# A change to a kernel

A Trainium2 kernel in raw Bass. Each change is traced through the code before it is run; then its result is given, and at the end why.

## The inputs

From the reference program:

~~~python
kernel_name = 'mk_xattn_ffn_d1_seqx_r4_7ac368'
~~~

The reference program's inputs, by name, type and shape:

~~~text
x: float32 [16, 256, 256]
ctx_1024: float32 [16, 256, 256]
mask_1x1xSxS2_ik0: int32 [1, 1, 256, 256]
L0_xattn_Wq_w: float32 [256, 256]
L0_xattn_Wq_b: float32 [256]
L0_xattn_Wk_w: float32 [256, 256]
L0_xattn_Wk_b: float32 [256]
L0_xattn_Wv_w: float32 [256, 256]
L0_xattn_Wv_b: float32 [256]
L0_xattn_Wo_w: float32 [256, 256]
L0_xattn_Wo_b: float32 [256]
L0_ffn_gate_w: float32 [8, 256]
L0_ffn_experts_gate_up: float32 [8, 704, 256]
L0_ffn_experts_down: float32 [8, 256, 352]
L0_ffn_shared_gate_w: float32 [704, 256]
L0_ffn_shared_up_w: float32 [704, 256]
L0_ffn_shared_down_w: float32 [256, 704]
L0_ffn_shared_expert_gate_w: float32 [1, 256]
~~~

## The kernel

This version passes the check below. Parts that the changes do not touch are left out, as marked.

~~~python
import concourse.bass as bass
from concourse import mybir
from contextlib import ExitStack
FP32 = mybir.dt.float32
FP16 = mybir.dt.float16
BF16 = mybir.dt.bfloat16
INT32 = mybir.dt.int32
UINT32 = mybir.dt.uint32
ALU = mybir.AluOpType
ACT = mybir.ActivationFunctionType
AX = mybir.AxisListType
P = 128
D = 256
NB = 16
SEQ = 256
TOK = NB * SEQ
NT = TOK // P
TT = SEQ // P
DC = D // P
H = 16
DK = D // H
NP = H // 2
HG = 4
HP = HG // 2
NE = 8
INTER = 352
NX = NE + 2
IC = [128, 128, 96]
FW = 2 * DC * INTER + len(IC) * D
NC = len(IC)
SHARED = 2 * INTER
TAIL = SHARED - 5 * P
SUP = [(0, 2 * NC), (DC * 2 * NC * P + NC * D, 2 * NC - 1)]
SDOWN = [DC * 2 * NC * P, 2 * FW - NC * D]
UP0 = DC * INTER
DOWN0 = 2 * DC * INTER
ROWS = 48
EPS = 1e-5
MASKED = 2.0 ** 30
SCALE = DK ** -0.5
BLK = 512
NBLK = TOK // BLK
BT = BLK // P
TOPK = 2
NTILE = TOPK * TOK // P + NE - 1
REGION = TOK + P
XROWS = NE * REGION
NG = NE + 1
FILL = 6
BEFORE = 7
CHUNK = 256
STEPS = [(blk, e) for blk in range(NBLK) for e in range(2)]
SW = 2 * 2 * FW
TERMS = ((0, 0), (1, 0), (0, 1))
QUARTERS = ((0, 0), (1, 1), (0, 1), (1, 0))
def merged(n, c):
    return n % 2 == 1 and c == NC - 1
def ups(n, c):
    return (2 * NC - 1) * (n // 2) + NC * (n % 2) + c + 1
class Routing:
    pass
def block_kernel(nc, x, ctx, mask, w_in, bias_in, w_o, ffn_in, gate_in, ident_in, consts_in, tri_in, out, qk_scratch,
                 m_scratch, den_scratch, hT_dram, sw_dram, expert_rows, sorted_out):
    with ExitStack() as life:
        sb = lambda stack, n, s, t: stack.enter_context(nc.sbuf_tensor(n, s, t))
        sem = lambda n: life.enter_context(nc.semaphore(n))
# ... lines 67 to 71 left out
        moe.identh = sb(life, "identh", [P, P], FP16)
# ... lines 73 to 107 left out
        moe.ps_st = [life.enter_context(nc.psum_tensor(f"ps_st{i}", [P, 4 * SEQ], FP32)) for i in range(2)]
        moe.ps_o = life.enter_context(nc.psum_tensor("ps_o", [P, HG * SEQ], FP32))
        moe.ps_m = [life.enter_context(nc.psum_tensor(f"ps_m{i}", [P, 2 * SEQ], FP32)) for i in range(2)]
# ... lines 111 to 118 left out
        moe.ps_d = [moe.ps_o[:, 0:2 * D], moe.ps_o[:, 2 * D:4 * D], moe.ps_m[0][:, :], moe.ps_m[1][:, :]]
# ... lines 120 to 126 left out
        def carve(cols, kind, parts=P):
            width = cols if kind == FP16 else 2 * cols
            at = used[0]
            used[0] += (width + 15) // 16 * 16
            region = moe.qk[0][0:parts, :, :].rearrange("p a t -> p (a t)")[:, at:at + width]
            return region if kind == FP16 else region.bitcast(kind)
# ... lines 133 to 136 left out
        moe.after = carve(NE, INT32)
# ... lines 138 to 142 left out
def attention(nc, sb, sem, xr, fwh, fwl, ident, moe, x, ctx, mask, w_in, bias_in, w_o, ffn_in, gate_in, ident_in,
              consts_in, tri_in, qk_scratch, m_scratch, den_scratch, hT_dram, sw_dram, expert_rows):
    identh, neghalf, gh, gl = moe.identh, moe.neghalf, moe.gh, moe.gl
    ones = moe.tri[:, P:2 * P]
    with ExitStack() as here:
        t = lambda n, s, d: sb(here, n, s, d)
        WA = 3 * DC * D + HP * D
        STAGE = FW // 2
# ... lines 151 to 206 left out
        WQ, WK, WV, WO = 0, DC * D, 2 * DC * D, 3 * DC * D
# ... lines 208 to 244 left out
        ITER = NB + 5
        LATE, AWAY = 1, 2
        LAG_S, LAG_T, LAG_V = 8, 20, 21
# ... lines 248 to 258 left out
        RING = ("mt", "rt", "xt", "ct", "q", "k", "v", "ht", "o", "rk")
        def uses(i, u):
            return [(kind, b) for kind in RING for b in range(NB + 1) if when.get((kind, b)) == 8 * i + u]
        def now(kind, i, u):
            return [b for b in range(NB) if when.get((kind, b)) == 8 * i + u]
# ... lines 264 to 273 left out
        def wait_bank(eng, k):
            if use[k] // 2:
                eng.wait_ge(s_free[use[k] % 2], use[k] // 2)
        def units(i, u):
            g = 8 * i + u
            found = []
            for late in (LAG_S, LAG_T, LAG_V):
                found.append(divmod(g - late, 8) if 0 <= g - late < 8 * NB else None)
            return found
        pair, before = {}, {}
# ... lines 284 to 293 left out
        def wait_pair(eng, k):
            if before[k]:
                eng.wait_ge(s_mx if before[k][0] == "S" else s_e, before[k][1] + 1)
        halves = [(e, part) for e in [NE, NE + 1, *range(NE)] for part in range(2)]
        EXTRA, EXTRA_FROM = len(halves) - NB + 1, 5
# ... lines 299 to 305 left out
        def dividing(i, u):
            g = 8 * i + u - LAG_V - 7
            late = NB - 1
            usual = [(b, g - 8 * b) for b in range(max(0, g // 8 - 1), min(late, g // 8 + 1)) if 0 <= g - 8 * b <= 8]
            return usual + [(late, step) for n, step in enumerate((0, 1, 2, 3, 4, 6, 7)) if g == 8 * late + n]
        def sums_across(eng, b):
            eng.wait_ge(s_oc, b + 1)
            if b:
                eng.wait_ge(s_rw, 32 * b)
            for half, sums in enumerate((oj, odd)):
                eng.dma_start(den[64 * half:64 * half + 64, :],
                              sums[DK:P:32, :].rearrange("j (k c) -> j k c", k=16)).then_inc(s_dr, 16)
        def join(eng, b):
            eng.wait_ge(s_dr, 32 * (b + 1))
            for j in range(4):
                eng.dma_start(oj[32 * j + DK:32 * j + 2 * DK, :], odd[32 * j:32 * j + DK, :]).then_inc(s_join, 16)
        def shares_out(eng, b):
            eng.wait_ge(s_rc, b + 1)
            for half in range(2):
                shares = den_scratch[b, 1, :].rearrange("(j a k c) -> a j k c", a=2, j=4, k=16)[half, :, :, :]
                eng.dma_start(shares, den[64 * half:64 * half + 64, :]).then_inc(s_rw, 16)
        def shares_in(eng, b):
            eng.wait_ge(s_rw, 32 * (b + 1))
            if b:
                eng.wait_ge(s_onl, b)
            shares = den_scratch[b, 1, :].rearrange("(r c) -> r c", c=HP * SEQ)
            eng.dma_start(rb[:, :], shares.unsqueeze(1).broadcast_to([8, DK, HP * SEQ])).then_inc(s_rr, 16)
# ... lines 333 to 339 left out
        FROM, SKIP = 8 * NB + LAG_S, (143, 149, 155)
        filler = dict(zip((g for g in range(FROM, 8 * ITER) if g not in SKIP), queue))
        LAST_T = 8 * NB - 1 + LAG_T
# ... lines 343 to 346 left out
        def filled(i, u):
            return filler.get(8 * i + u)
        def down_to(n, j):
            return (ps_st[0] if n < 2 else ps_o)[:, j * D:(j + 1) * D]
        def taken(i, u, kind):
            found = filler.get(8 * i + u - 1)
            return found[1:] if found and found[0] == kind else None
# ... lines 354 to 361 left out
        ps_g, ps_u, ps_d = moe.ps_g, moe.ps_u, moe.ps_d
# ... lines 363 to 365 left out
        def _(eng):
            xv = x.rearrange("(n p) d -> p n d", p=P)
            cv = ctx.rearrange("(b t p) d -> b p t d", p=P, t=TT)
            def load_c(b):
                if b:
                    eng.wait_ge(s_ct, b)
                eng.dma_start(c32[:, :, :], cv[b, :, :, :]).then_inc(s_c, 16)
# ... lines 373 to 383 left out
            def load_x(n):
                eng.dma_start(xr[:, 4 * n:4 * n + 4, :], xv[:, 4 * n:4 * n + 4, :]).then_inc(s_x[n], 16)
# ... lines 386 to 392 left out
            def load_half(j):
                eng.wait_ge(s_awl, 3 + j)
                if j and halves[j - 1][0] >= NE:
                    e, part = halves[j - 1]
                    cols = slice(part * STAGE, (part + 1) * STAGE)
                    for n, w in enumerate((fwh, fwl)):
                        whole = slice((e - NE) * FW + cols.start, (e - NE) * FW + cols.stop)
                        eng.dma_start(sw_dram[n, :, whole], w[:, place(e), cols]).then_inc(s_sw, 16)
                e, part = halves[j]
                eng.dma_start(aw32[:, :], ffn_in[e, :, part * STAGE:(part + 1) * STAGE]).then_inc(s_fw, 16)
            for i in range(ITER):
                if i != 1:
# ... lines 405 to 479 left out
        def _(eng):
            chain = [0]
            def link(ins):
                chain[0] += 1
                ins.then_inc(s_pch, 1)
                eng.wait_ge(s_pch, chain[0])
            eng.memset(neghalf[:, :], -0.5).then_inc(s_const, 1)
            eng.wait_ge(s_const, 1)
            def power(b):
                eng.wait_ge(s_stat, b + 1)
                if b >= 2:
                    eng.wait_ge(s_xn, b - 1)
                link(eng.tensor_scalar(ve[b % 2][:, :], mv[b % 2][:, :, 1], EPS, None, ALU.add))
                eng.tensor_tensor(rstd[b % 2][:, :], ve[b % 2][:, :], neghalf[:, 0:TT], ALU.pow).then_inc(s_pow, 1)
# ... lines 494 to 508 left out
            def halves_of(j):
                e, part = halves[j]
                pieces = [slice(n * STAGE // 4, (n + 1) * STAGE // 4) for n in range(4)]
                return (e, pieces, *(w[:, place(e), part * STAGE:(part + 1) * STAGE] for w in (fwh, fwl)))
            def high_half(j):
                e, pieces, hi, _ = halves_of(j)
                eng.wait_ge(s_fw, 16 * (j + 1))
                if e == place(NE):
                    eng.wait_ge(s_sw, 16 * 8)
                for cols in pieces:
                    last = eng.tensor_copy(hi[:, cols], aw32[:, cols])
                last.then_inc(s_fwd, 1)
            def low_half(j):
                _, pieces, hi, lo = halves_of(j)
                eng.wait_ge(s_fwd, j + 1)
                for cols in pieces:
                    last = eng.tensor_tensor(lo[:, cols], aw32[:, cols], hi[:, cols], ALU.subtract)
                last.then_inc(s_awl, 1)
# ... lines 527 to 562 left out
            for b in range(ITER - 7, NB):
                eng.wait_ge(s_rh, b + 1)
                eng.wait_ge(s_rl, b + 1)
                scatter(eng, moe, b, hrow[b % 3], expert_rows)
        @block.scalar
        def _(eng):
# ... lines 569 to 595 left out
            for i in range(ITER):
                for u in range(8):
# ... lines 598 to 650 left out
                    if (i, u) == (0, 2):
# ... lines 652 to 661 left out
                        eng.activation(identb[:, :], ident[:, :], ACT.Copy).then_inc(s_idb, 1)
                        eng.activation(identh[:, :], ident[:, :], ACT.Copy).then_inc(s_idb, 1)
                    _, st, pv = units(i, u)
                    if st:
# ... lines 666 to 723 left out
        def _(eng):
            chain = [0]
            def link(ins):
                chain[0] += 1
                ins.then_inc(s_dch, 1)
                eng.wait_ge(s_dch, chain[0])
            def stats(b):
                eng.wait_ge(s_x[b // 2], 16)
                if b >= 2:
                    eng.wait_ge(s_pow, b - 1)
                for tt in range(TT):
                    last = eng.bn_stats(st6[:, tt, :], xr[:, TT * b + tt, :])
                link(last)
                for tt in range(TT):
                    last = eng.bn_aggr(mv[b % 2][:, tt, :], st6[:, tt, :])
                link(last)
                eng.nop().then_inc(s_stat, 1)
            def normalise(b):
                eng.wait_ge(s_pow, b + 1)
                link(eng.tensor_tensor(rsa[:, :], rstd[b % 2][:, :], anyq[:, :], ALU.mult))
                if b:
                    eng.wait_ge(s_xt, b)
                if b >= 6:
                    eng.wait_ge(s_rl, b - 5)
                for tt in range(TT):
                    last = eng.tensor_scalar(xn[:, tt, :], xr[:, TT * b + tt, :], mv[b % 2][:, tt, 0:1],
                                             rsa[:, tt:tt + 1], ALU.subtract, ALU.mult)
                last.then_inc(s_xn, 1)
                eng.wait_ge(s_xn, b + 1)
# ... lines 753 to 795 left out
            def combine_filler(n):
                blk, e = STEPS[n]
                for j in range(BT):
                    if j % 2 == 0:
                        eng.wait_ge(moe.f_dn, 2 * n + j // 2 + 1)
                    if j == 0 and n:
                        eng.wait_ge(moe.f_acc, 2 * n)
                    tile = xr[:, BT * blk + j, :]
                    src = down_to(n, j)
                    last = eng.scalar_tensor_tensor(tile, src, moe.wshared[:, BT * blk + j:BT * blk + j + 1], tile,
                                                    ALU.mult, ALU.add)
                    if j % 2:
                        last.then_inc(moe.f_acc, 1)
            eng.memset(bhl[:, :], 0.0).then_inc(s_ones, 1)
            stats(0)
# ... lines 811 to 937 left out
        def _(eng):
            mm = eng.matmul
            def masks(ps, plain, turned):
                for hh, c in QUARTERS:
                    rows, to = slice(64 * hh, 64 * hh + 64), slice(64 * c, 64 * c + 64)
                    bias = plain if hh == c else turned
                    mm(ps[to, 2 * hh * SEQ:2 * (hh + 1) * SEQ], identb[rows, rows],
                       bias[rows, :].unsqueeze(1).broadcast_to([64, 2, SEQ]), start=True, stop=False)
            def scores(b, n):
# ... lines 947 to 955 left out
                for pp in range(2):
                    for hh, c in QUARTERS:
                        rows = slice(64 * hh, 64 * hh + ROWS)
                        at, first = (2 * hh + pp) * SEQ, qt * P + 64 * c
                        last = mm(ps_s[64 * c:64 * c + 64, at:at + SEQ], qs[b % 3][rows, 2 * hg + pp, first:first + 64],
                                  ks[b % 3][rows, 2 * hg + pp, :], start=False, stop=pp == 1)
                last.then_inc(s_s, 1)
            def scores_t(b, n):
# ... lines 964 to 969 left out
                for pp in range(2):
                    for hh, c in QUARTERS:
                        rows = slice(64 * hh, 64 * hh + ROWS + 1)
                        at, first = (2 * hh + pp) * SEQ, kt * P + 64 * c
                        last = mm(ps_t[64 * c:64 * c + 64, at:at + SEQ], ks[b % 3][rows, 2 * hg + pp, first:first + 64],
                                  qs[b % 3][rows, 2 * hg + pp, :], start=False, stop=pp == 1)
                last.then_inc(s_st, 1)
            def values(b, hg):
# ... lines 978 to 985 left out
                for kt in range(TT):
                    for j in range(4):
                        last = mm(ps_o[32 * j:32 * j + DK + 1, hg * SEQ:(hg + 1) * SEQ], vx[b % 3][:, kt, 4 * hg + j, :],
                                  expo[(8 * b + 2 * hg + kt) % 4][:, 2 * (j % 2) + j // 2, :], start=kt == 0, stop=kt == TT - 1)
                last.then_inc(s_pv, 1)
            def transposes(kind, b, src):
                wait_bank(eng, (kind, b))
                o = bank((kind, b))
                for dc in range(DC):
                    for tt in range(TT):
                        at = dc * SEQ + tt * P
                        last = eng.transpose(o[:, at:at + P], src[:, tt, dc * P:(dc + 1) * P], ident[:, :])
                return last
            def project(kind, b, w0, srcT, ones, bias):
                wait_bank(eng, (kind, b))
                o = bank((kind, b))
                for hh in range(2):
                    oo = o[:, hh * SEQ:(hh + 1) * SEQ]
                    mm(oo, bhl[:, bias * D + hh * P:bias * D + (hh + 1) * P], ones, start=True, stop=False)
                    for dc in range(DC):
                        at = w0 + dc * D + hh * P
                        for wl, xl in TERMS:
                            w = (awh, awl)[wl]
                            last = mm(oo, w[:, at:at + P], srcT[xl][:, dc * SEQ:(dc + 1) * SEQ], start=False,
                                      stop=dc == DC - 1 and xl == 1)
                return last
            def shared_piece(i, u):
                piece = filled(i, u)
                if piece and piece[0] == "up":
# ... lines 1015 to 1022 left out
                    for half, o, s_out in ((0, ps_g[side(k)], moe.f_gd), (1, ps_u[side(k)], moe.f_ud)):
# ... lines 1024 to 1033 left out
                        if behind_down.get(k) is not None:
                            eng.wait_ge(moe.f_acc, 2 * behind_down[k] + half + 1)
                        shared_up(eng, moe, n, c, half, o).then_inc(s_out, 1)
                elif piece:
# ... lines 1038 to 1045 left out
                    else:
                        eng.wait_ge(moe.f_acc, 2 * n)
                    for j in range(BT):
                        last = shared_down(eng, moe, n, j, down_to(n, j), f_hi[n % 2], f_lo[n % 2])
# ... lines 1050 to 1052 left out
            for i in range(ITER):
                for u in range(8):
# ... lines 1055 to 1060 left out
                    for kind, b in uses(i, u):
                        if kind == "o":
                            wait_bank(eng, (kind, b))
                            eng.wait_ge(s_onl, b + 1)
                            for tt in range(TT):
                                o = bank((kind, b))[:, tt * D:(tt + 1) * D]
                                mm(o, ones, bhl[:, 3 * D:4 * D], start=True, stop=False)
                                for hg in range(HP):
                                    for wl, xl in TERMS:
                                        w = (woh, wol)[wl]
                                        last = mm(o, (onh, onl)[xl][:, hg, tt * P:(tt + 1) * P],
                                                  w[:, hg * D:(hg + 1) * D], start=False,
                                                  stop=hg == HP - 1 and xl == 1)
                            last.then_inc(s_o, 1)
                        elif kind == "ht":
# ... lines 1076 to 1121 left out
                        elif kind == "v":
# ... lines 1123 to 1125 left out
                            for tt in range(TT):
                                o = bank((kind, b))[:, tt * D:(tt + 1) * D]
                                mm(o, ones, bhl[:, 2 * D:3 * D], start=True, stop=False)
                                for dc in range(DC):
                                    for wl, xl in TERMS:
                                        w = (awh, awl)[wl]
                                        at = dc * SEQ + tt * P
                                        last = mm(o, cT[xl][:, at:at + P], w[:, WV + dc * D:WV + (dc + 1) * D],
                                                  start=False, stop=dc == DC - 1 and xl == 1)
                            last.then_inc(s_v, 1)
                    if (i, u) == (0, 2):
# ... lines 1137 to 1144 left out
                        for qt in range(TT):
                            last = mm(bank("any")[:, qt * P:(qt + 1) * P], anyq[:, qt:qt + 1].broadcast_to([P, P]), ident[:, :],
                                      start=True, stop=True)
                        last.then_inc(s_anyb, 1)
# ... lines 1149 to 1155 left out
def route(eng, link, moe, b, s_sel):
# ... lines 1157 to 1163 left out
        last = eng.max(moe.best[:, TT * b + tt, :], moe.sc[:, tt, :])
    link(last)
    for tt in range(TT):
        last = eng.max_index(moe.which[:, tt, :], moe.best[:, TT * b + tt, :], moe.sc[:, tt, :])
# ... lines 1168 to 1172 left out
    eng.tensor_tensor(moe.sel[:, b % 2, :, :], moe.chosen[:, 0, :, :], moe.chosen[:, 1, :, :], ALU.add).then_inc(s_sel, 1)
def logits(eng, link, moe, ps, s_sub):
    found = ps[:, 0:16 * TT].rearrange("p (t c) -> p t c", c=16)
    eng.tensor_copy(moe.gate[:, :], found[:, :, NE])
    link(eng.tensor_reduce(moe.top[:, :], found[:, :, 0:NE], axis=AX.X, op=ALU.max))
    eng.tensor_tensor(moe.ex[:, :, :], found[:, :, 0:NE], moe.top[:, :].unsqueeze(2).broadcast_to([P, TT, NE]),
                      ALU.subtract).then_inc(s_sub, 1)
def ranks(eng, moe, ps, b):
    below, ones = moe.tri[:, 0:P], moe.tri[:, P:2 * P]
    first, second = moe.sel[:, b % 2, 0, :], moe.sel[:, b % 2, 1, :]
    eng.matmul(ps[:, 64:72], below, first, start=True, stop=True)
    eng.matmul(ps[:, 72:80], below, second, start=True, stop=False)
    eng.matmul(ps[:, 72:80], ones, first, start=False, stop=True)
    eng.matmul(ps[:, 80:88], ones, first, start=True, stop=False)
    return eng.matmul(ps[:, 80:88], ones, second, start=False, stop=True)
def places(eng, link, moe, ps):
    link(eng.tensor_tensor(moe.place[:, :, :], ps[:, 64:80].rearrange("p (t e) -> p t e", t=TT),
                           moe.base.unsqueeze(1).broadcast_to([P, TT, NE]), ALU.add))
    link(eng.tensor_tensor(moe.base, ps[:, 80:88], moe.base, ALU.add))
def slots_of(eng, link, moe, b):
    rows = slice(TT * b, TT * b + TT)
    link(eng.tensor_tensor(moe.pick[:, :, :, :], moe.chosen[:, :, :, :],
                           moe.place[:, :, :].unsqueeze(1).broadcast_to([P, TOPK, TT, NE]), ALU.mult))
    link(eng.tensor_reduce(moe.slotf[:, :, :], moe.pick[:, :, :, :], axis=AX.X, op=ALU.add))
    eng.tensor_copy(moe.slot[:, :, rows], moe.slotf[:, :, :]).then_inc(moe.s_slot, 1)
def scatter(eng, moe, b, hrow, expert_rows):
    eng.wait_ge(moe.s_slot, b + 1)
    for tt in range(TT):
        for j in range(TOPK):
            n = TT * b + tt
            eng.indirect_dma_start(expert_rows, bass.IndirectOffsetOnAxis(moe.slot[:, j, n:n + 1], 0),
                                   hrow[:, tt, :], None).then_inc(moe.s_sc[b % 3], 16)
def exponentials(eng, moe, b):
    eng.activation(moe.ex[:, :, :], moe.ex[:, :, :], ACT.Exp).then_inc(moe.s_ex, 1)
    eng.activation(moe.wshared[:, TT * b:TT * b + TT], moe.gate[:, :], ACT.Exp, scale=-1.0).then_inc(moe.s_ex, 1)
def transpose_rows(eng, moe, ps, hrow):
    o = ps[:, :].bitcast(FP16)
    for part in range(2 * DC):
        for tt in range(TT):
            at = part * SEQ + tt * P
            last = eng.transpose(o[:, at:at + P], hrow[:, tt, part * P:(part + 1) * P], moe.identh[:, :])
    return last
def router(eng, moe, ps, hT):
    for tt in range(TT):
        for dc in range(DC):
            for wl, xl in TERMS:
                last = eng.matmul(ps[:, 16 * tt:16 * tt + NG], hT[:, xl, dc, tt * P:(tt + 1) * P],
                                  (moe.gh, moe.gl)[wl][:, dc, :], start=dc == 0 and (wl, xl) == (0, 0),
                                  stop=dc == DC - 1 and xl == 1)
    return last
def shared_weights(eng, moe, sw_dram, i):
    cols = slice(i * CHUNK, (i + 1) * CHUNK)
    part = sum(cols.start >= end for end in (SDOWN[0], SUP[1][0], SDOWN[1]))
    eng.dma_start(moe.sw[:, :, cols], sw_dram[:, :, cols].rearrange("l p w -> p l w")).then_inc(moe.f_w[part], 16)
def chunks(part):
    ends = (0, SDOWN[0], SUP[1][0], SDOWN[1], 2 * FW)
    return 16 * ((ends[part + 1] - ends[part]) // CHUNK)
def shared_rows(eng, moe, hT_dram, blk):
    if blk >= 2:
        eng.wait_ge(moe.f_gd, NC * 2 * (blk - 1))
    eng.dma_start(moe.hT[blk % 2][:, :, :, :, :].rearrange("p b l c t -> p b (l c t)"),
                  hT_dram[2 * blk:2 * blk + 2, :, :].rearrange("b p c -> p b c")).then_inc(moe.f_ht[blk % 2], 16)
def shared_gate(eng, link, moe, tiles):
    eng.wait_ge(moe.s_ex, 2 * (tiles[-1] // TT + 1))
    cols = moe.wshared[:, tiles[0]:tiles[-1] + 1]
    link(eng.tensor_scalar(cols, cols, 1.0, None, ALU.add))
    link(eng.reciprocal(cols, cols))
def shared_up(eng, moe, n, c, half, o):
    blk, e = STEPS[n]
    first, blocks = SUP[e]
    col = (blocks // 2 + c) if half else blocks - 1 if merged(n, c) else c
    for dc in range(DC):
        at = first + (dc * blocks + col) * P
        for wl, xl in TERMS:
            last = eng.matmul(o[:, :], moe.sw[:, wl, at:at + P], moe.hT[blk % 2][:, :, xl, dc, :],
                              start=dc == 0 and (wl, xl) == (0, 0), stop=dc == DC - 1 and xl == 1)
    return last
def shared_down(eng, moe, n, j, o, hh, hl):
    e = STEPS[n][1]
    for c in range(NC):
        at = SDOWN[e] + c * D
        for wl, xl in ((0, 0), (1, 0)) if merged(n, c) else TERMS:
            last = eng.matmul(o, (hh, hl)[xl][:, c, j * P:(j + 1) * P], moe.sw[:, wl, at:at + D],
                              start=c == 0 and (wl, xl) == (0, 0),
                              stop=c == NC - 1 and (wl, xl) == ((1, 0) if merged(n, c) else (0, 1)))
    return last
def ffn(nc, sb, sem, xr, fwh, fwl, ident, moe, consts_in, hT_dram, sw_dram, expert_rows, sorted_out, out):
    identh, best, wshared, slot = moe.identh, moe.best, moe.wshared, moe.slot
    if True:
        NGB = 5
        NXG, NHR, NHT, LATER = 4, 3, 4, 3
        carve = moe.carve
        consts = moe.consts
        regions = consts[:, 0:NE]
        tile_starts = consts[:, 2 * NE:2 * NE + NT]
        tile_ids = consts[:, 2 * NE + NT:2 * NE + NT + NTILE]
        zero_row, after = moe.zero_row, moe.after
        prod = carve(TOPK * NT * NE, FP32).rearrange("p (j n e) -> p j n e", j=TOPK, n=NT)
        cmp_ = carve(NE * NT, FP32)
        cross = carve(NTILE * (NE - 1), FP32, 1).rearrange("p (n e) -> p n e", n=NTILE)
        ends = [carve(NE, FP32) for i in range(2)]
        ntl = carve(NE, FP32)
        held = carve(NE, FP32)
        step_up = carve(NE, FP32)
        emapf = carve(NTILE, FP32, 1)
        emap = carve(NTILE, INT32, 1)
        rowsf = carve(NTILE, FP32, 1)
        rowmap = carve(NTILE, INT32, 1)
        norm = moe.xn[:, :, :].rearrange("p t d -> p (t d)")
        slotf, shift, packed = (norm[:, TOPK * NT * i:TOPK * NT * (i + 1)].rearrange("p (j n) -> p j n", j=TOPK) for i in range(3))
        packed = packed.bitcast(UINT32)
        flat_expo = [e[:, :, :].rearrange("p a t -> p (a t)") for e in moe.expo]
        halfs = [e.bitcast(FP16) for e in flat_expo]
        xgT = [halfs[0][:, 2 * D * i:2 * D * (i + 1)].rearrange("p (l c t) -> p l c t", l=2, c=DC) for i in range(NXG)]
        ys = [flat_expo[1][:, D * (i + 1):D * (i + 2)] for i in range(3)]
        ya = [y.rearrange("p (j d) -> p j d", j=TOPK)
              for y in (flat_expo[2][:, 0:2 * D], flat_expo[2][:, 2 * D:4 * D], flat_expo[3][:, 0:2 * D],
                        flat_expo[3][:, 2 * D:4 * D], moe.vx[0][:, 0:2 * D])]
        gs, hf, hh, hl = moe.gs, moe.hf, moe.hh, moe.hl
        ps_g, ps_u, ps_d = moe.ps_g, moe.ps_u, moe.ps_d
        wide = 2 * NC * P
        hr = [halfs[2][:, 0:wide], halfs[2][:, wide:2 * wide], halfs[3][:, 0:wide]]
        hrT = [h.rearrange("p (l c t) -> p l c t", l=2, c=NC)
               for h in (moe.awl[:, 0:wide], moe.awl[:, wide:2 * wide], moe.hl0[:, 0:wide], moe.hl0[:, wide:2 * wide])]
        f_c, f_after = moe.f_c, moe.f_after
        f_pad = sem("f_pad"); f_emap = sem("f_emap")
        f_rows = sem("f_rows")
        f_gd, f_ud, f_si, f_hf, f_hh = moe.f_gd, moe.f_ud, moe.f_si, moe.f_hf, moe.f_hh
        f_hl, f_dn, f_acc = moe.f_hl, moe.f_dn, moe.f_acc
        f_out = sem("f_out")
        f_dch = sem("f_dch")
        r_x = [sem(f"r_x{i}") for i in range(NXG)]
        r_hx = [sem(f"r_hx{i}") for i in range(NHT)]
        r_g = sem("r_g"); r_u = sem("r_u"); r_si = sem("r_si"); r_hf = sem("r_hf")
        r_hh = sem("r_hh"); r_hl = sem("r_hl"); r_y = sem("r_y"); r_ys = sem("r_ys")
        r_pad = sem("r_pad")
        r_st = [sem(f"r_st{i}") for i in range(3)]
        r_ga = [sem(f"r_ga{i}") for i in range(NGB)]
        r_add = sem("r_add")
        block = moe.block
        @block.sync
        def _(eng):
            def load(k):
                if k == 0:
                    eng.wait_ge(f_after, 2)
                    for e in range(NE):
                        end = eng.value_load(after[0:1, e:e + 1], min_val=e * REGION, max_val=e * REGION + TOK)
                        eng.dma_start(expert_rows[bass.ds(end, P), :], zero_row[:, :]).then_inc(f_pad, 16)
                    for i in range(3):
                        eng.wait_ge(moe.s_sc[i], 64 * len(range(i, NB, 3)))
                    eng.wait_ge(f_pad, 16 * NE)
                    eng.wait_ge(f_rows, 1)
                at = eng.value_load(rowmap[0:1, k:k + 1], min_val=0, max_val=XROWS - P)
                if k >= NXG:
                    eng.wait_ge(r_u, k - NXG + 1)
                eng.dma_start_transpose(xgT[k % NXG].rearrange("p l c t -> p (l c) t"),
                                        expert_rows[bass.ds(at, P), :]).then_inc(r_x[k % NXG], 16)
            def turn(k):
                eng.wait_ge(r_hl, k + 1)
                if k >= NHT:
                    eng.wait_ge(r_y, k - NHT + 1)
                eng.dma_start_transpose(hrT[k % NHT].rearrange("p l c t -> p (l c) t"), hr[k % NHR])\
                    .then_inc(r_hx[k % NHT], 16)
            for k in range(NTILE + NXG):
                if k < NTILE:
                    load(k)
                if k >= NXG:
                    turn(k - NXG)
            eng.wait_ge(moe.s_tw, 16 * NB)
            for blk in range(BEFORE // 2 + 1, NBLK):
                shared_rows(eng, moe, hT_dram, blk)
            ov = out.rearrange("(n p) d -> p n d", p=P)
            for n in range(2 * NBLK):
                eng.wait_ge(r_add, 2 * n + 2)
                eng.wait_ge(f_acc, 4 * (n // 2) + 3 + n % 2)
                eng.dma_start(ov[:, 2 * n:2 * n + 2, :], xr[:, 2 * n:2 * n + 2, :]).then_inc(f_out, 16)
            eng.wait_ge(f_out, 16 * 2 * NBLK)
        @block.gpsimd
        def _(eng):
            for k in range(NTILE):
                eng.wait_ge(r_ys, k + 1)
                eng.dma_start(sorted_out[k * P:(k + 1) * P, :], ys[k % 3][:, :]).then_inc(r_st[k % 3], 16)
            for i in range(3):
                eng.wait_ge(r_st[i], 16 * len(range(i, NTILE, 3)))
            eng.wait_ge(f_rows, 2)
            for n in range(NT):
                if n >= NGB:
                    eng.wait_ge(r_add, n - NGB + 1)
                for j in range(2):
                    eng.indirect_dma_start(ya[n % NGB][:, j, :], None, sorted_out,
                                           bass.IndirectOffsetOnAxis(packed[:, j, n:n + 1], 0)).then_inc(r_ga[n % NGB], 16)
        @block.scalar
        def _(eng):
            def shared(n):
                for c in range(NC):
                    k = NC * n + c
                    rows = slice(P - TAIL, P) if merged(n, c) else slice(0, P)
                    eng.wait_ge(f_gd, k + 1)
                    if k >= 2:
                        eng.wait_ge(f_hf, k - 1)
                    eng.activation(gs[k % 2][rows, :], ps_g[k % 2][0:TAIL if merged(n, c) else P, :], ACT.Silu).then_inc(f_si, 1)
                    eng.wait_ge(f_hf, k + 1)
                    if n >= 2:
                        eng.wait_ge(f_dn, 2 * (n - 1))
                    eng.activation(hh[n % 2][rows, c, :], hf[k % 2][rows, :], ACT.Copy).then_inc(f_hh, 1)
            for n in range(FILL, BEFORE):
                shared(n)
            for k in range(NTILE + LATER):
                if k < NTILE:
                    eng.wait_ge(r_g, k + 1)
                    if k >= 2:
                        eng.wait_ge(r_hf, k - 1)
                    else:
                        eng.wait_ge(f_hf, NC * BEFORE)
                    eng.activation(gs[k % 2][:, 0:INTER], ps_g[k % 2][:, 0:INTER], ACT.Silu).then_inc(r_si, 1)
                if 0 <= k - 1 < NTILE:
                    b = k - 1
                    eng.wait_ge(r_hf, b + 1)
                    if b >= NHR:
                        eng.wait_ge(r_hx[(b - NHR) % NHT], 16 * ((b - NHR) // NHT + 1))
                    eng.activation(hr[b % NHR][:, 0:NC * P], hf[b % 2][:, 0:NC * P], ACT.Copy).then_inc(r_hh, 1)
                if 0 <= k - LATER < NTILE:
                    b = k - LATER
                    eng.wait_ge(r_y, b + 1)
                    if b >= 3:
                        eng.wait_ge(r_st[b % 3], 16 * (b // 3))
                    eng.activation(ys[b % 3][:, :], ps_d[2 + b % 2][:, 0:D], ACT.Copy).then_inc(r_ys, 1)
            for n in range(BEFORE, len(STEPS)):
                shared(n)
        @block.vector
        def _(eng):
            chain = [0]
            def link(ins):
                chain[0] += 1
                ins.then_inc(f_dch, 1)
                eng.wait_ge(f_dch, chain[0])
            def tables():
# ... lines 1410 to 1421 left out
                link(eng.tensor_scalar(step_up[:, :], ntl[:, :], -float(P), float(REGION), ALU.mult, ALU.add))
                link(eng.tensor_tensor(cross[:, :, :], ends[at][0:1, 0:NE - 1].unsqueeze(1).broadcast_to([1, NTILE, NE - 1]),
                                       tile_ids[0:1, :].unsqueeze(2).broadcast_to([1, NTILE, NE - 1]), ALU.is_le))
                link(eng.tensor_reduce(emapf[:, :], cross[:, :, :], axis=AX.X, op=ALU.add))
                eng.tensor_copy(emap[:, :], emapf[:, :]).then_inc(f_emap, 1)
                yield
                link(eng.tensor_tensor(cross[:, :, :], cross[:, :, :],
                                       step_up[0:1, 0:NE - 1].unsqueeze(1).broadcast_to([1, NTILE, NE - 1]), ALU.mult))
                link(eng.tensor_reduce(rowsf[:, :], cross[:, :, :], axis=AX.X, op=ALU.add))
                link(eng.scalar_tensor_tensor(rowsf[:, :], tile_ids[0:1, :], float(P), rowsf[:, :], ALU.mult, ALU.add))
# ... lines 1432 to 1449 left out
            def combine(n):
                blk, e = STEPS[n]
                for j in range(BT):
                    if j % 2 == 0:
                        eng.wait_ge(f_dn, 2 * n + j // 2 + 1)
                    if j == 0 and n:
                        eng.wait_ge(f_acc, 2 * n)
                    if j == 0 and added[0] > BT * blk:
                        eng.wait_ge(r_add, min(added[0], BT * (blk + 1)))
                    tile = xr[:, BT * blk + j, :]
                    src = ps_d[2 * (n % 2) + j // 2][:, (j % 2) * D:(j % 2 + 1) * D]
                    last = eng.scalar_tensor_tensor(tile, src, wshared[:, BT * blk + j:BT * blk + j + 1], tile, ALU.mult, ALU.add)
                    if j % 2:
                        last.then_inc(f_acc, 1)
                combined[0] = n + 1
            def shared(n, also=iter(())):
                for c in range(NC):
                    k = NC * n + c
                    rows = slice(P - TAIL, P) if merged(n, c) else slice(0, P)
                    eng.wait_ge(f_si, k + 1)
                    if not merged(n, c):
                        eng.wait_ge(f_ud, ups(n, c))
                    if k >= 2:
                        eng.wait_ge(f_hl, k - 1)
                    up = ps_g if merged(n, c) else ps_u
                    eng.tensor_tensor(hf[k % 2][rows, :], up[k % 2][rows, :], gs[k % 2][rows, :], ALU.mult).then_inc(f_hf, 1)
                    eng.wait_ge(f_hh, k + 1)
                    low = hh[n % 2][0:TAIL, c, :] if merged(n, c) else hl[n % 2][:, c, :]
                    eng.tensor_tensor(low, hf[k % 2][rows, :], hh[n % 2][rows, c, :], ALU.subtract).then_inc(f_hl, 1)
                    next(also, None)
            def gathered(n):
                eng.wait_ge(r_ga[n % NGB], 32 * (n // NGB + 1))
                tile = xr[:, n, :]
                if combined[0] > 2 * (n // BT):
                    eng.wait_ge(f_acc, 2 * min(combined[0], 2 * (n // BT) + 2))
                link(eng.scalar_tensor_tensor(tile, ya[n % NGB][:, 0, :], best[:, n, 0:1], tile, ALU.mult, ALU.add))
                eng.scalar_tensor_tensor(tile, ya[n % NGB][:, 1, :], best[:, n, 1:2], tile, ALU.mult, ALU.add)\
                    .then_inc(r_add, 1)
                added[0] = n + 1
            sorting = tables()
            eng.wait_ge(moe.s_st, 8 * NB)
            next(sorting)
            shared_gate(eng, link, moe, range(2 * TT * FILL - 2 * TT, NT))
            for n in range(FILL, BEFORE):
                shared(n, sorting)
                combine(n - 1)
            combine(BEFORE - 1)
            for i in range(2):
                eng.memset(hf[i][:, INTER:3 * P], 0.0).then_inc(r_pad, 1)
            eng.wait_ge(r_pad, 2)
            for k in range(NTILE + 1):
                if k < NTILE:
                    eng.wait_ge(r_si, k + 1)
                    eng.wait_ge(r_u, k + 1)
                    if k >= 2:
                        eng.wait_ge(r_hl, k - 1)
                    eng.tensor_tensor(hf[k % 2][:, 0:INTER], ps_u[k % 2][:, 0:INTER], gs[k % 2][:, 0:INTER],
                                      ALU.mult).then_inc(r_hf, 1)
                if k % 4 == 3:
                    next(sorting, None)
                if k:
                    b = k - 1
                    eng.wait_ge(r_hh, b + 1)
                    eng.tensor_tensor(hr[b % NHR][:, NC * P:wide], hf[b % 2][:, 0:NC * P], hr[b % NHR][:, 0:NC * P],
                                      ALU.subtract).then_inc(r_hl, 1)
            for n in range(BEFORE, len(STEPS)):
                shared(n)
                if n > BEFORE:
                    combine(n - 1)
                    while added[0] < (4 * (n - BEFORE)):
                        gathered(added[0])
            combine(len(STEPS) - 1)
        @block.tensor
        def _(eng):
            mm = eng.matmul
            def up(n):
                blk, e = STEPS[n]
                if e == 0:
                    eng.wait_ge(moe.f_ht[blk % 2], 16 * (blk // 2 + 1))
                for c in range(NC):
                    k = NC * n + c
                    for half, o, s_out in ((0, ps_g[k % 2], f_gd), (1, ps_u[k % 2], f_ud)):
                        if merged(n, c) and half:
                            continue
                        if n == BEFORE and c < 2:
                            eng.wait_ge(r_hf, NTILE)
                        elif n == FILL and c < 2:
                            eng.wait_ge(f_hf, k - 1)
                        else:
                            eng.wait_ge(f_si if half == 0 and not merged(n - (c < 2), (c + 1) % NC) else f_hf, k - 1)
                        shared_up(eng, moe, n, c, half, o).then_inc(s_out, 1)
            def down(n):
                eng.wait_ge(f_hl, NC * n + NC)
                if n == FILL - 1:
                    eng.wait_ge(moe.s_free[0], moe.ring_uses[0])
                    eng.wait_ge(moe.s_free[1], moe.ring_uses[1])
                eng.wait_ge(f_acc, 2 * (n - 1))
                if n == BEFORE:
                    eng.wait_ge(r_ys, NTILE)
                for j in range(BT):
                    last = shared_down(eng, moe, n, j, ps_d[2 * (n % 2) + j // 2][:, (j % 2) * D:(j % 2 + 1) * D],
                                       hh[n % 2], hl[n % 2])
                    if j % 2:
                        last.then_inc(f_dn, 1)
            for n in range(FILL, BEFORE):
                up(n)
                down(n - 1)
            down(BEFORE - 1)
            expert = [None]
            eng.wait_ge(f_emap, 1)
            experts = {}
            for k in range(NTILE + LATER):
                if k < NTILE:
                    experts[k] = e = eng.value_load(emap[0:1, k:k + 1], min_val=0, max_val=NE - 1)
                    eng.wait_ge(r_x[k % NXG], 16 * (k // NXG + 1))
                    for w0, o, s_out in ((0, ps_g[k % 2], r_g), (UP0, ps_u[k % 2], r_u)):
                        if k >= 2:
                            eng.wait_ge(r_si if w0 == 0 else r_hf, k - 1)
                        else:
                            eng.wait_ge(f_hf, NC * BEFORE)
                        for dc in range(DC):
                            for wl, xl in TERMS:
                                last = mm(o[:, 0:INTER], xgT[k % NXG][:, xl, dc, :],
                                          (fwh, fwl)[wl][:, bass.ds(e, 1), w0 + dc * INTER:w0 + (dc + 1) * INTER],
                                          start=dc == 0 and (wl, xl) == (0, 0), stop=dc == DC - 1 and xl == 1)
                        last.then_inc(s_out, 1)
                if 0 <= k - LATER < NTILE:
                    b = k - LATER
                    eng.wait_ge(r_hx[b % NHT], 16 * (b // NHT + 1))
                    if b >= 2:
                        eng.wait_ge(r_ys, b - 1)
                    else:
                        eng.wait_ge(f_acc, 2 * BEFORE)
                    e = experts.pop(b)
                    for c in range(NC):
                        at = DOWN0 + c * D
                        for wl, xl in TERMS:
                            last = mm(ps_d[2 + b % 2][:, 0:D], hrT[b % NHT][:, xl, c, :],
                                      (fwh, fwl)[wl][:, bass.ds(e, 1), at:at + D],
                                      start=c == 0 and (wl, xl) == (0, 0), stop=c == NC - 1 and xl == 1)
                    last.then_inc(r_y, 1)
            for n in range(BEFORE, len(STEPS)):
                up(n)
                if n > BEFORE:
                    down(n - 1)
            down(len(STEPS) - 1)
def kernel(x, ctx_1024, mask_1x1xSxS2_ik0, L0_xattn_Wq_w, L0_xattn_Wq_b, L0_xattn_Wk_w, L0_xattn_Wk_b,
           L0_xattn_Wv_w, L0_xattn_Wv_b, L0_xattn_Wo_w, L0_xattn_Wo_b, L0_ffn_gate_w, L0_ffn_experts_gate_up,
           L0_ffn_experts_down, L0_ffn_shared_gate_w, L0_ffn_shared_up_w, L0_ffn_shared_down_w,
           L0_ffn_shared_expert_gate_w):
    import numpy as np
    import concourse.bacc as bacc
    from concourse.bass_utils import run_bass_kernel_spmd
    a = np.asarray
    halves = np.concatenate([np.arange(hh * DK + d, D, 2 * DK) for hh in range(2) for d in range(DK)])
    def rows(w):
        return a(w).reshape(DC, P, -1).transpose(1, 0, 2).reshape(P, -1)
    w_in = np.concatenate([rows(a(L0_xattn_Wq_w)[:, halves]), rows(a(L0_xattn_Wk_w)[:, halves]), rows(L0_xattn_Wv_w)], 1)
    bias = np.concatenate([a(L0_xattn_Wq_b)[halves], a(L0_xattn_Wk_b)[halves], a(L0_xattn_Wv_b), a(L0_xattn_Wo_b)])[None]
    w_o = a(L0_xattn_Wo_w).reshape(HP, 2, 4, DK, D).transpose(2, 1, 3, 0, 4).reshape(P, HP * D)
    ffn_w = np.zeros((NX, P, FW), np.float32)
    for e in range(NE):
        ffn_w[e, :, 0:UP0] = rows(a(L0_ffn_experts_gate_up)[e, :INTER].T)
        ffn_w[e, :, UP0:DOWN0] = rows(a(L0_ffn_experts_gate_up)[e, INTER:].T)
        padded = np.zeros((len(IC) * P, D), np.float32)
        padded[0:INTER] = a(L0_ffn_experts_down)[e].T
        ffn_w[e, :, DOWN0:] = padded.reshape(len(IC), P, D).transpose(1, 0, 2).reshape(P, -1)
    gate, up, down = a(L0_ffn_shared_gate_w).T, a(L0_ffn_shared_up_w).T, a(L0_ffn_shared_down_w).T
# ... lines 1618 to 1625 left out
    router = np.concatenate([a(L0_ffn_gate_w), a(L0_ffn_shared_expert_gate_w)]).T
    consts = np.concatenate([np.arange(NE) * REGION, np.arange(NE), np.arange(NT) * P, np.arange(NTILE)]).astype(np.float32)
    consts = np.concatenate([np.broadcast_to(consts, (P, 2 * NE + NT + NTILE)), np.arange(P, dtype=np.float32)[:, None]], 1)
    tri = np.concatenate([np.triu(np.ones((P, P)), 1), np.ones((P, P))], 1).astype(np.float16)
    arrays = {
# ... lines 1631 to 1637 left out
    d = {k: nc.dram_tensor(k, v.shape, mybir.dt.from_np(v.dtype), kind="ExternalInput").ap() for k, v in arrays.items()}
    out = nc.dram_tensor("out_dram", (TOK, D), FP32, kind="ExternalOutput").ap()
    qk_scratch = nc.dram_tensor("qk_scratch", (NB, 2, 2, 2, P, SEQ), FP16, kind="Internal").ap()
    m_scratch = nc.dram_tensor("m_scratch", (NB, H, SEQ), FP16, kind="Internal").ap()
    sw_dram = nc.dram_tensor("sw_dram", (2, P, 2 * FW), FP16, kind="Internal").ap()
    hT_dram = nc.dram_tensor("hT_dram", (NB, P, 2 * DC * SEQ), FP16, kind="Internal").ap()
    den_scratch = nc.dram_tensor("den_scratch", (NB, 2, H * SEQ), FP32, kind="Internal").ap()
    expert_rows = nc.dram_tensor("expert_rows", (XROWS, 2 * D), FP16, kind="Internal").ap()
    sorted_out = nc.dram_tensor("sorted_out", (NTILE * P, D), FP32, kind="Internal").ap()
    block_kernel(nc, d["x_dram"], d["ctx_dram"], d["mask_dram"], d["w_in_dram"], d["bias_dram"], d["w_o_dram"],
                 d["ffn_dram"], d["router_dram"], d["ident_dram"], d["consts_dram"], d["tri_dram"], out, qk_scratch,
                 m_scratch, den_scratch, hT_dram, sw_dram, expert_rows, sorted_out)
    r = run_bass_kernel_spmd(nc, [arrays], core_ids=[0])
    return r.results[0]["out_dram"].reshape(NB, SEQ, D)
~~~

## The check

Each version is built for the chip and then run in the instruction-level simulator with its race detector on. The run must end, and the outputs must be finite and agree with the reference within bounds. A version can fail by a data race, a semaphore race, a deadlock, NaN or inf, wrong values, a read of memory that it has not written, or a refusal by the build. The simulator fills memory that was never written with NaN and refuses most reads of bytes that still belong to an earlier tile.

## Change 1, to the kernel above

~~~diff
--- before.py
+++ after.py
@@ -1260,7 +1260,7 @@
     identh, best, wshared, slot = moe.identh, moe.best, moe.wshared, moe.slot
     if True:
         NGB = 5
-        NXG, NHR, NHT, LATER = 4, 3, 4, 3
+        NHR, NHT, LATER, AHEAD = 3, 4, 3, 2
         carve = moe.carve
         consts = moe.consts
         regions = consts[:, 0:NE]
@@ -1283,13 +1283,15 @@
         packed = packed.bitcast(UINT32)
         flat_expo = [e[:, :, :].rearrange("p a t -> p (a t)") for e in moe.expo]
         halfs = [e.bitcast(FP16) for e in flat_expo]
-        xgT = [halfs[0][:, 2 * D * i:2 * D * (i + 1)].rearrange("p (l c t) -> p l c t", l=2, c=DC) for i in range(NXG)]
+        xg = [halfs[0][:, 2 * D * i:2 * D * (i + 1)] for i in range(3)]
+        xgT = [h.rearrange("p (l c t) -> p l c t", l=2, c=DC) for h in (halfs[0][:, 6 * D:8 * D], halfs[1][:, 0:2 * D])]
         ys = [flat_expo[1][:, D * (i + 1):D * (i + 2)] for i in range(3)]
         ya = [y.rearrange("p (j d) -> p j d", j=TOPK)
               for y in (flat_expo[2][:, 0:2 * D], flat_expo[2][:, 2 * D:4 * D], flat_expo[3][:, 0:2 * D],
                         flat_expo[3][:, 2 * D:4 * D], moe.vx[0][:, 0:2 * D])]
         gs, hf, hh, hl = moe.gs, moe.hf, moe.hh, moe.hl
         ps_g, ps_u, ps_d = moe.ps_g, moe.ps_u, moe.ps_d
+        half_of = lambda ps: ps[:, :].bitcast(FP16)
         wide = 2 * NC * P
         hr = [halfs[2][:, 0:wide], halfs[2][:, wide:2 * wide], halfs[3][:, 0:wide]]
         hrT = [h.rearrange("p (l c t) -> p l c t", l=2, c=NC)
@@ -1301,9 +1303,9 @@
         f_hl, f_dn, f_acc = moe.f_hl, moe.f_dn, moe.f_acc
         f_out = sem("f_out")
         f_dch = sem("f_dch")
-        r_x = [sem(f"r_x{i}") for i in range(NXG)]
+        r_x = [sem(f"r_x{i}") for i in range(3)]
         r_hx = [sem(f"r_hx{i}") for i in range(NHT)]
-        r_g = sem("r_g"); r_u = sem("r_u"); r_si = sem("r_si"); r_hf = sem("r_hf")
+        r_t = sem("r_t"); r_tx = sem("r_tx"); r_g = sem("r_g"); r_u = sem("r_u"); r_si = sem("r_si"); r_hf = sem("r_hf")
         r_hh = sem("r_hh"); r_hl = sem("r_hl"); r_y = sem("r_y"); r_ys = sem("r_ys")
         r_pad = sem("r_pad")
         r_st = [sem(f"r_st{i}") for i in range(3)]
@@ -1323,21 +1325,20 @@
                     eng.wait_ge(f_pad, 16 * NE)
                     eng.wait_ge(f_rows, 1)
                 at = eng.value_load(rowmap[0:1, k:k + 1], min_val=0, max_val=XROWS - P)
-                if k >= NXG:
-                    eng.wait_ge(r_u, k - NXG + 1)
-                eng.dma_start_transpose(xgT[k % NXG].rearrange("p l c t -> p (l c) t"),
-                                        expert_rows[bass.ds(at, P), :]).then_inc(r_x[k % NXG], 16)
+                if k >= 3:
+                    eng.wait_ge(r_t, k - 2)
+                eng.dma_start(xg[k % 3][:, :], expert_rows[bass.ds(at, P), :]).then_inc(r_x[k % 3], 16)
             def turn(k):
                 eng.wait_ge(r_hl, k + 1)
                 if k >= NHT:
                     eng.wait_ge(r_y, k - NHT + 1)
                 eng.dma_start_transpose(hrT[k % NHT].rearrange("p l c t -> p (l c) t"), hr[k % NHR])\
                     .then_inc(r_hx[k % NHT], 16)
-            for k in range(NTILE + NXG):
+            for k in range(NTILE + AHEAD):
                 if k < NTILE:
                     load(k)
-                if k >= NXG:
-                    turn(k - NXG)
+                if k >= AHEAD:
+                    turn(k - AHEAD)
             eng.wait_ge(moe.s_tw, 16 * NB)
             for blk in range(BEFORE // 2 + 1, NBLK):
                 shared_rows(eng, moe, hT_dram, blk)
@@ -1497,6 +1498,13 @@
             for i in range(2):
                 eng.memset(hf[i][:, INTER:3 * P], 0.0).then_inc(r_pad, 1)
             eng.wait_ge(r_pad, 2)
+            def transposed(k):
+                eng.wait_ge(r_t, k + 1)
+                if k >= 2:
+                    eng.wait_ge(r_u, k - 1)
+                eng.tensor_copy(xgT[k % 2][:, :, :, :],
+                                half_of(ps_d[0])[:, 0:4 * P].rearrange("p (l c t) -> p l c t", l=2, c=DC)).then_inc(r_tx, 1)
+            transposed(0)
             for k in range(NTILE + 1):
                 if k < NTILE:
                     eng.wait_ge(r_si, k + 1)
@@ -1505,6 +1513,8 @@
                         eng.wait_ge(r_hl, k - 1)
                     eng.tensor_tensor(hf[k % 2][:, 0:INTER], ps_u[k % 2][:, 0:INTER], gs[k % 2][:, 0:INTER],
                                       ALU.mult).then_inc(r_hf, 1)
+                if k + 1 < NTILE:
+                    transposed(k + 1)
                 if k % 4 == 3:
                     next(sorting, None)
                 if k:
@@ -1556,12 +1566,25 @@
                 down(n - 1)
             down(BEFORE - 1)
             expert = [None]
+            def rows_T(k):
+                eng.wait_ge(r_x[k % 3], 16 * (k // 3 + 1))
+                if k:
+                    eng.wait_ge(r_tx, k)
+                else:
+                    eng.wait_ge(f_acc, 2 * BEFORE)
+                for part in range(2):
+                    for dc in range(DC):
+                        at = part * DC + dc
+                        last = eng.transpose(half_of(ps_d[0])[:, at * P:(at + 1) * P],
+                                             xg[k % 3][:, at * P:(at + 1) * P], identh[:, :])
+                last.then_inc(r_t, 1)
             eng.wait_ge(f_emap, 1)
             experts = {}
+            rows_T(0)
             for k in range(NTILE + LATER):
                 if k < NTILE:
                     experts[k] = e = eng.value_load(emap[0:1, k:k + 1], min_val=0, max_val=NE - 1)
-                    eng.wait_ge(r_x[k % NXG], 16 * (k // NXG + 1))
+                    eng.wait_ge(r_tx, k + 1)
                     for w0, o, s_out in ((0, ps_g[k % 2], r_g), (UP0, ps_u[k % 2], r_u)):
                         if k >= 2:
                             eng.wait_ge(r_si if w0 == 0 else r_hf, k - 1)
@@ -1569,7 +1592,7 @@
                             eng.wait_ge(f_hf, NC * BEFORE)
                         for dc in range(DC):
                             for wl, xl in TERMS:
-                                last = mm(o[:, 0:INTER], xgT[k % NXG][:, xl, dc, :],
+                                last = mm(o[:, 0:INTER], xgT[k % 2][:, xl, dc, :],
                                           (fwh, fwl)[wl][:, bass.ds(e, 1), w0 + dc * INTER:w0 + (dc + 1) * INTER],
                                           start=dc == 0 and (wl, xl) == (0, 0), stop=dc == DC - 1 and xl == 1)
                         last.then_inc(s_out, 1)
~~~

### Trace

1. The diff, hunk by hunk.
   - Constants: `NXG` (4) is removed and `AHEAD` (2) is added. `NHR, NHT, LATER` stay 3, 4, 3.
   - Buffers: `xg` is three FP16 slots in `halfs[0]` (columns 0:6D). `xgT` becomes two slots, `halfs[0][:, 6*D:8*D]` and `halfs[1][:, 0:2*D]`. `half_of` is a bitcast helper.
   - Semaphores: `r_x` shrinks to 3. `r_t` and `r_tx` are new.
   - Sync: `load(k)` becomes a plain DMA into `xg[k % 3]`, and from k = 3 on it waits on `r_t`. `turn` now runs `AHEAD` behind.
   - Vector: `transposed(k)` copies `half_of(ps_d[0])` into `xgT[k % 2]` and increments `r_tx`. It is called with 0 before the loop and with k+1 inside it.
   - Tensor: `rows_T(k)` is defined and `rows_T(0)` is called. The gate/up section now waits `r_tx` at k+1 and reads `xgT[k % 2]`.

2. Space for the new slots. `ys` takes `flat_expo[1][:, D*(i+1):D*(i+2)]`, which starts at FP32 column D. `halfs[1][:, 0:2*D]` is FP16 columns 0 to 511, or 1024 bytes, which is FP32 columns 0 to 255. Since D = 256, the two ranges meet without overlapping. In `halfs[0]`, the old code's four slots already reached column 8D, and the new layout covers the same 8D (three `xg` slots and one `xgT` slot). No new bytes are allocated.

3. Is the new PSUM target free and legal? `moe.ps_d[0]` is `moe.ps_o[:, 0:2 * D]`: 512 FP32 columns, one 2 KiB bank. The FP16 view has 1024 columns and the transposes write columns 0 to 511, in runs of 128 that start on 4-byte boundaries. The Trainium skill's PSUM page says transposes write the input dtype uncast, and that for 2-byte elements each lands at its own address when runs are of unit step, even length and word aligned. Each transpose overwrites and nothing accumulates here, so bit clearing between the four does no harm. Vector reads FP16 from PSUM, which is allowed at element alignment.

4. Who used that bank last? `down(BEFORE - 1)` is n = 6, so `ps_d[2 * (n % 2) + j // 2]` gives `ps_d[0]` and `ps_d[1]`. Their reader is `combine(6)`, which increments `f_acc` twice, as each step does, so after seven steps the value is 14. `rows_T(0)` takes the else branch, `eng.wait_ge(f_acc, 2 * BEFORE)`, which waits for 14. The expert downs use `ps_d[2 + b % 2]`, other banks. That access closes.

5. The first load. `load(0)` keeps its old waits on `f_after`, `s_sc`, `f_pad` and `f_rows`, then raises `r_x[0]` to 16. The body of `tables`, which raises `f_rows`, is partly left out. Yet in the old code Vector's first expert step waited on `r_si` at 1, which depended on `r_x[0]`, so `f_rows` had to reach 1 before the loop. `transposed(0)` stands at the same point and asks no more. Loads 1 and 2 have no slot wait, and they use fresh slots.

6. Tile 0 across engines, with values.
   - Tensor: `rows_T(0)` waits `r_x[0]` ≥ 16 and `f_acc` ≥ 14, issues four transposes, and the last sets `r_t` = 1.
   - Vector: `transposed(0)` waits `r_t` ≥ 1, skips the `r_u` wait, copies into `xgT[0]`, and sets `r_tx` = 1.
   - Tensor, loop k = 0: waits `r_tx` ≥ 1, then gate and up set `r_g` = 1 and `r_u` = 1.
   - Scalar, k = 0: `r_si` = 1.
   - Vector, k = 0: waits `r_si` ≥ 1 and `r_u` ≥ 1, and the product sets `r_hf` = 1.
   Tile 0 orders every access it makes up to this point.

7. Tile 1. Vector, still in k = 0, meets `if k + 1 < NTILE:` with NTILE = 2*4096/128 + 7 = 71, so `transposed(1)` runs and its first line is `eng.wait_ge(r_t, k + 1)`, a wait for `r_t` ≥ 2. Which instruction makes `r_t` 2?
   The only increment is `last.then_inc(r_t, 1)` inside `rows_T`. Each call increments once.
   The only call is `rows_T(0)`, placed before `for k in range(NTILE + LATER):`. The tensor loop is printed in full. After the diff it holds the value load, `eng.wait_ge(r_tx, k + 1)`, the gate/up matmuls, and the down section under `if 0 <= k - LATER < NTILE`. None of these calls `rows_T`. No hunk follows the `xgT[k % 2]` one, and the left-out parts of `ffn` lie in `tables` and just after it on Vector, while `rows_T` is local to the tensor function.

8. Could the hunk arithmetic hide a further call? Hunk `-1556,12 +1566,25` adds 13 lines: twelve for `rows_T` and one for `rows_T(0)`. That moves the offset from 10 to 23, and the last hunk is `-1569,7 +1592,7`, whose offset is 23. No unshown line was added, and a call placed after it would need a hunk of its own. So `r_t` ends at 1.

9. Where each engine stops.
   - Vector: at `transposed(1)`, `r_t` ≥ 2 with `r_t` = 1.
   - Tensor, k = 1: at `eng.wait_ge(r_tx, k + 1)`, `r_tx` ≥ 2 with `r_tx` = 1. Its only producer is the Vector copy that is blocked.
   - Scalar, k = 1: at `r_g` ≥ 2, which Tensor has not made.
   - Sync, k = 2: `load(2)` goes out, then `turn(0)` waits `r_hl` ≥ 1. Vector makes that increment in its k = 1 iteration, behind the blocked call.
   - Pool: at `r_ys` ≥ 1.
   Even past `turn(0)`, `load(3)` would pass with `r_t` ≥ 1 but `load(4)` needs 2. No engine can free another.

10. Does anything fail earlier? The `r_t` / `r_tx` pair alternates strictly, so neither is a wait that different increments can meet. `r_x` has one semaphore per slot, and slots 0, 1 and 2 take one DMA each before the stop. `xgT[0]` is written once and read after `r_tx`. The last earlier use of the expo bytes behind `xgT` is attention work, and Vector writes `xgT[0]` only after `r_t`, which follows Tensor's attention matmuls on a queue where matmuls complete in program order per the skill's TensorE page. The plain load of `expert_rows` reads the same rows that the old transposing load read. No access found here beats the stop.

11. Weighing. The missing later transposes block on every schedule at tile 1 of 71, and no timing can avoid it. No output row reaches the DMA out, so wrong values cannot be the first symptom. The forecast is a deadlock: Vector waiting for `r_t` ≥ 2 and Tensor for `r_tx` ≥ 2, with Scalar, Sync and Pool held behind them.

Verdict before the run: it deadlocks (chance of passing: 2 in 100).

### Result

The version deadlocked.

~~~text
DeadlockException: Deadlock detected!
simulate(): machine quiescent with 6 timeline(s) still parked — deadlock:
  Core 0: DVE is stuck at I-13449 (TensorCopy, kernel.py:1505): r_t (Sem227) is 1 and must be >= 2. Everything found on this core that adds to it has run; PE I-14591 (Matmult, kernel.py:1578) is the last in program order.
  Core 0: ACT is stuck at I-12569 (EventSemaphore, just before kernel.py:1388): r_g (Sem229) is 1 and must be >= 2. PE I-14680 (Matmult, kernel.py:1595) would add 1, but comes 10 instructions after I-14658, where PE is stuck; 69 more instructions would add to it.
  Core 0: PE is stuck at I-14658 (EventSemaphore, just before kernel.py:1595): r_tx (Sem228) is 1 and must be >= 2. DVE I-13449 (TensorCopy, kernel.py:1505) would add 1, but DVE is stuck at it; 69 more instructions would add to it.
  Core 0: SP is stuck at I-10892 (DmaTransposeAnt, kernel.py:1335): r_hl (Sem234) is 0 and must be >= 1. DVE I-13457 (TensorTensor, kernel.py:1523) would add 1, but comes 5 instructions after I-13449, where DVE is stuck; 70 more instructions would add to it.
  Core 0: PL is stuck at I-12181 (DMACopy, kernel.py:1355): r_ys (Sem236) is 0 and must be >= 1. ACT I-12584 (Activation, kernel.py:1400) would add 1, but comes 9 instructions after I-12569, where ACT is stuck; 70 more instructions would add to it.
~~~

## Trying a fix

Step 7 found it: `rows_T(0)` is the sole call, so `r_t` stays 1 while DVE's `transposed(1)` needs 2, and PE then parks on `r_tx` at 1. Each later tile needs one `rows_T(k + 1)`, issued after tile k's gate and up matmuls.

~~~diff
--- before.py
+++ after.py
@@ -1597,4 +1597,6 @@
                                           start=dc == 0 and (wl, xl) == (0, 0), stop=dc == DC - 1 and xl == 1)
                         last.then_inc(s_out, 1)
+                    if k + 1 < NTILE:
+                        rows_T(k + 1)
                 if 0 <= k - LATER < NTILE:
                     b = k - LATER
~~~

Calls 1 to 70 bring `r_t` to 71. Each waits for its load and for `r_tx` at k + 1, so the copy has drained the bank. `load(k + 1)` follows `turn(k - 2)`, whose `r_hl` and `r_y` need only earlier tiles, so no cycle appears. `xgT[k % 2]` is guarded by `r_u`. The remaining risk is the first write of `halfs[1][:, 0:2 * D]`, should a left-out line place another buffer there. Chance of passing: 89 in 100.

The patched version passed the check.

The run confirms that the deadlock is gone and outputs agree; the patched version was not run on a chip. The patch cures the fault: all 71 tiles now get their transposes, and nothing of the change is given up. Its `r_tx` wait at k + 1 has already been met by Tensor in the same iteration, so it adds no order. The feared clash over `halfs[1][:, 0:2 * D]` did not show.

## Why change 1 failed

A wait above the total of all increments never ends: a per-tile wait needs a producer for every tile. The rule comes from the code and the message. Before the change `load(k)` supplied one transposing DMA per tile, and its `r_x` increment was what Tensor waited for as the sign that the tile's `xgT` slot was filled. A chip would hang too (not run), as the Trainium skill's page "Debugging Trainium Hangs" lists unsatisfiable semaphore waits as a cause.

The trace in hindsight. The deciding steps 7, 8 and 9 hold. Step 8's recount is right: twelve lines plus one make 13, and the offset goes from 10 to 23. Step 9's stopping points match the message on all five engines it lists. Step 5 leaned on left-out lines of `tables` for `f_rows`; the first run bears it out, since `r_t` = 1 needs `load(0)`, which waits for `f_rows`. Step 10's account of the attention work's last use of the expo bytes rests partly on left-out lines; the patched version raised no race there. No second fault showed.

To carry over. When a change replaces a loading path with a per-tile handshake between two engines, count the calls of the producer over the whole loop against the last value the consumer waits for, not just the first trip.
